# A change to a kernel

A Trainium2 kernel in raw Bass. Each change is traced through the code before it is run; then its result is given, and at the end why.

## The inputs

The reference program's inputs, by name, type and shape:

~~~text
x: float32 [128, 32, 128]
itok_B_0_15: int32 [128]
itok_B_0_8: int32 [128]
L0_cond_weights: float32 [16, 128, 128]
L0_cond_b: float32 [16, 128]
L0_ffn_w_router: float32 [16, 128]
L0_ffn_gate_up_proj: float32 [16, 128, 512]
L0_ffn_down_proj: float32 [16, 256, 128]
L0_ffn_w_gate: float32 [256, 128]
L0_ffn_w_up: float32 [256, 128]
L0_ffn_w_down: float32 [128, 256]
L1_cond_W1: float32 [10, 128, 32]
L1_cond_b1: float32 [10, 32]
L1_cond_W2: float32 [10, 32, 128]
L1_cond_b2: float32 [10, 128]
L1_cond_gamma: float32 [10, 128]
L1_cond_beta: float32 [10, 128]
L1_ffn_router_w: float32 [128, 8]
L1_ffn_w1: float32 [8, 128, 512]
L1_ffn_b1: float32 [8, 512]
L1_ffn_w2: float32 [8, 512, 128]
L1_ffn_b2: float32 [8, 128]
L1_ffn_sw1: float32 [128, 512]
L1_ffn_sb1: float32 [512]
L1_ffn_sw2: float32 [512, 128]
L1_ffn_sb2: float32 [128]
~~~

## The kernel

This version passes the check below. Parts that the changes do not touch are left out, as marked.

~~~python
import concourse.bass as bass
from concourse import mybir
from contextlib import ExitStack
def adaln_moe_two_layers(
    nc: bass.Bass,
    x: bass.AP,
    subj: bass.AP,
    lang: bass.AP,
    c0_w: bass.AP,
    c0_b: bass.AP,
    f0_router: bass.AP,
    f0_gate_up: bass.AP,
# ... lines 13 to 32 left out
):
# ... lines 34 to 41 left out
    P = 128
    T, H = x.shape
    B = subj.shape[1]
    S = T // B
    NSUB = c0_w.shape[0]
    E0, _, F0x2 = f0_gate_up.shape
# ... lines 48 to 51 left out
    E1, _, F1 = f1_w1.shape
# ... lines 53 to 60 left out
    NT = T // P
    G = 4
    NG = NT // G
# ... lines 64 to 67 left out
    NBLK = NT + E0 - 1
# ... lines 69 to 74 left out
    ROW = H + 2
# ... lines 76 to 96 left out
    with ctx:
        def sb(name, shape, dt=fp32):
            return ctx.enter_context(nc.sbuf_tensor(name, shape, dt))
        def sem(name):
            return ctx.enter_context(nc.semaphore(name))
        acc = sb("acc", [P, NT, H])
        featT = sb("featT", [P, T])
        disp = sb("disp", [P, NT, ROW])
# ... lines 105 to 123 left out
        w1l = [sb(f"w1l{k}", [P, F1], fp32r) for k in range(2)]
        w2r = [sb(f"w2r{k}", [P, C1, H]) for k in range(2)]
        assert NG == 8 and F1 == G * H
        lastY = [b[:, :, :] for b in y0g + nrm] + [b[:, :].rearrange("p (i h) -> p i h", h=H) for b in w1r]
        NX = GPE
        grp_x = [sb(f"grp_x{k}", [P, U, ROW]) for k in range(NX)]
        grp_y = [sb(f"grp_y{k}", [P, U, H]) for k in range(NX)]
        xh = [sb(f"xh{k}", [P, GP], fp32r) for k in range(2)]
        xl = [sb(f"xl{k}", [P, GP], fp32r) for k in range(2)]
        used = (2 * NG + 4 + 2) * GP + 10 * F1 + 2 * NX * ROW + 2 * NX * H + 4 * GP + 2 * NCH * P
        sb("spare", [P, NSUB * H + E0 * (C0 * H + 2 * F0x2) - used])
# ... lines 135 to 142 stand in the diff
        a_w1 = sb("a_w1", [P, NCH * P])
        a_w2 = sb("a_w2", [P, NCH, H])
        a_b1 = sb("a_b1", [P, NCH])
        sw1 = sb("sw1", [P, F1])
        sw2 = sb("sw2", [P, C1, H])
        sb1 = sb("sb1", [P, C1])
        sb2 = sb("sb2", [P, H])
        xT = [sb(f"xT{k}", [P, GP]) for k in range(2)]
        act = [sb(f"act{k}", [P, C1, GP]) for k in range(2)]
        sil = sb("sil", [P, C0, GP])
        b1r = [sb(f"b1r{k}", [P, C1]) for k in range(2)]
        b2r = [sb(f"b2r{k}", [P, H]) for k in range(2)]
        blk_x = [sb(f"blk_x{s}", [P, ROW]) for s in range(4)]
        act0, act1 = (a[:, C0:C1, :].rearrange("p c t -> p (c t)") for a in act)
        assert 4 * H + 2 * F0 <= (C1 - C0) * GP
        blk_y = [act0[:, s * H:(s + 1) * H] for s in range(4)]
        blk_i = [sb(f"blk_i{s}", [P, 1], i32) for s in range(8)]
        blk_xh = [sb(f"blk_xh{k}", [P, P], fp32r) for k in range(2)]
        blk_xl = [sb(f"blk_xl{k}", [P, P], fp32r) for k in range(2)]
        blk_s = [act0[:, 4 * H + k * F0:4 * H + (k + 1) * F0] for k in range(2)]
        blk_a = [act1[:, k * F0:(k + 1) * F0] for k in range(2)]
# ... lines 164 to 170 stand in the diff
        subjI = sb("subjI", [NSUB, B], i32)
        langI = sb("langI", [NLANG, B], i32)
        w0off = sb("w0off", [1, B], i32)
        rowI = sb("rowI", [P, 1], i32)
        rowF = sb("rowF", [P, 1])
        colL = sb("colL", [NLANG, NCH * P])
        other = sb("other", [NLANG, NCH * P], bf16)
        hot0 = sb("hot0", [NSUB, B])
        hot1 = sb("hot1", [NLANG, B])
        hot1b = sb("hot1b", [NLANG, B], bf16)
        c0bT = sb("c0bT", [P, B])
        gamT = sb("gamT", [P, B])
        betT = sb("betT", [P, B])
        RT = NT // 4
        assert RT % G == 0
        W = NT * E0
        assert W == NT * TOP_K * E1 and W == 512
        lg = sb("lg", [P, W])
# ... lines 189 to 194 left out
        before = sb("before", [P, E1], bf16)
        keep = sb("keep", [P, W])
        NR = NT // RT
        KQ = E0 * RT
        rst1 = sb("rst1", [P, KQ])
        rstL = sb("rstL", [P, E1 * NT])
        revE = sb("revE", [P, E0])
        baseE = sb("baseE", [P, E1])
        m1 = sb("m1", [P, NT])
        m3 = sb("m3", [P, NT])
        wk = sb("wk", [P, TOP_K, NT])
        wkB = sb("wkB", [P, NT])
        tokF = sb("tokF", [P, U])
        tokK = sb("tokK", [P, U])
        slotF = sb("slotF", [P, TOP_K, NT])
        slot = sb("slot", [P, TOP_K, NT], i32)
# ... lines 211 to 214 left out
        assert E0 * RT == KQ and 2 * E0 * NR + 8 * E0 + 2 * KQ == W
# ... lines 216 to 229 left out
        PS = [ctx.enter_context(nc.psum_tensor(f"PS{i}", [P, 512], fp32)) for i in range(8)]
# ... lines 231 to 243 left out
        poolk = sem("poolk")
        dch = sem("dch")
        dve_ready = sem("dve_ready")
        off_ready = sem("off_ready")
        pe_tab = sem("pe_tab")
        tab_done = sem("tab_done")
        pe_xt = sem("pe_xt")
        xT_done = sem("xT_done")
        pe_c = sem("pe_c")
        condA = sem("condA")
        pe_ht = sem("pe_ht")
# ... lines 255 to 261 stand in the diff
        pe_rank0 = sem("pe_rank0")
        slots0 = sem("slots0")
        blocks0 = sem("blocks0")
        scored = sem("scored")
        sc0 = [sem(f"sc0_{k}") for k in range(2)]
        rk0 = sem("rk0")
        bx_rows = sem("bx_rows")
        pe_bx = sem("pe_bx")
        pe_gu = sem("pe_gu")
        sil_done = sem("sil_done")
        act_done = sem("act_done")
# ... lines 273 to 290 left out
        b_xl = sem("b_xl")
        b_ws = sem("b_ws")
        b_w1 = sem("b_w1")
        b_rl = sem("b_rl")
        b_w2 = sem("b_w2")
        b_var = sem("b_var")
        b_std = sem("b_std")
        b_nb = sem("b_nb")
        b_nm = sem("b_nm")
        b_nt = sem("b_nt")
        b_xn = sem("b_xn")
# ... lines 302 to 308 stand in the diff
        mk1 = sem("mk1")
        pe_rank1 = sem("pe_rank1")
        slots1 = sem("slots1")
        codes0 = sem("codes0")
        codes1 = sem("codes1")
        sc1 = [[sem(f"sc1_{k}{h}") for h in range(2)] for k in range(2)]
        s_sp = sem("s_sp")
        s_hi = sem("s_hi")
        s_gu = sem("s_gu")
        s_sl = sem("s_sl")
        s_dn = sem("s_dn")
# ... lines 320 to 340 left out
        pool_turn = sem("pool_turn")
        block = ctx.enter_context(nc.Block())
        mm = nc.tensor.matmul
        def flat(a):
            return a.rearrange("p i h -> p (i h)")
        def at(ap, i):
            return ap[i] if isinstance(i, int) else ap[ds(i, 1)].squeeze(0)
        def residual(ops, eng, n):
            eng.wait_ge(y0_ld[n % 4], 16 * (n // 4 + 1))
            a = acc[:, n * G:(n + 1) * G, :]
            ops.tensor_tensor(a, a, y0g[n % 4][:, :, :], ALU.add).then_inc(x1_done, 1)
# ... lines 352 to 357 stand in the diff
            i0 = first_tiles[r]
            quarter = a[:, i0 // RT * RT * E1:(i0 // RT + 1) * RT * E1].rearrange("p (e i) -> p e i", i=RT)
            return quarter[:, :, i0 % RT:i0 % RT + round_tiles[r]]
        def split_rounds(n):
            return range(max(n - 3, 0) * (E0 // 2) // (NG - 2), max(n - 2, 0) * (E0 // 2) // (NG - 2))
        def tile(buf, i):
            return buf[:, i * P:(i + 1) * P]
        @block.sync
        def _(sp):
            sp.dma_start(acc[:, 0:G, :], x_g[0]).then_inc(x_ld[0], 16)
            sp.dma_start(w0off[:, :], subj).then_inc(ld_small, 16)
# ... lines 369 to 371 left out
            for dst, src in ((c0bs[:, :], c0_b), (gam[:, :], c1_gamma), (bet[:, :], c1_beta),
                             (rt0[:, :], f0_router), (rt1[:, :], f1_router)):
# ... lines 374 to 412 left out
            for k in range(2):
                sp.wait_ge(sc0[k], 16 * (NT // 2))
# ... lines 415 to 446 left out
            for k in range(TOP_K):
                for h in range(2):
                    sp.wait_ge(sc1[k][h], 16 * (NT // 2))
# ... lines 450 to 480 left out
        def _(pool):
            gp = nc.gpsimd
            gp.memset(ident[:, :], 0.0).then_inc(poolk, 1)
            pool.wait_ge(poolk, 1)
            gp.affine_select(out=ident[:, :], in_=ident[:, :], compare_op=ALU.not_equal, fill=1.0,
# ... lines 486 to 494 left out
            gp.memset(rst1[:, :].rearrange("p (e i) -> p e i", i=RT)[:, :, 0:1], 0.0).then_inc(poolk, 1)
            gp.memset(rstL[:, :].rearrange("p (e i) -> p e i", i=NT)[:, :, 0:1], 0.0).then_inc(poolk, 1)
# ... lines 497 to 510 left out
            gp.tensor_copy(disp[:, :, H:H + 1], codes[:, :].unsqueeze(2)).then_inc(codes0, 1)
            pool.wait_ge(zero0, 16 * (NBLKP // 4))
            pool.wait_ge(codes0, 1)
            for t in range(NT):
                if t % RT == 0:
                    pool.wait_ge(slots0, t // RT + 1)
                    pool.wait_ge(scored, t // RT + 1)
                    pool.wait_ge(tok_done, (t + RT) // G)
                gp.indirect_dma_start(rows0, bass.IndirectOffsetOnAxis(ap=slot[:, 0, t:t + 1], axis=0),
                                      disp[:, t, :], None, bounds_check=NBLKP * P - 1,
# ... lines 521 to 536 left out
            HT = NT // 2
            for k in range(TOP_K):
                for t in range(NT):
                    if k == 0 and t in first_tiles:
                        r = first_tiles.index(t)
                        pool.wait_ge(slots1, r + 1)
                        pool.wait_ge(b_tk, (t + round_tiles[r]) // G)
# ... lines 544 to 547 left out
                    gp.indirect_dma_start(rows1, bass.IndirectOffsetOnAxis(ap=slot[:, k, t:t + 1], axis=0),
                                          disp[:, t, :], None, bounds_check=E1 * CAP - 1,
# ... lines 550 to 571 left out
        def _(eng):
            sc = nc.scalar
            def cp(dst, src):
                return sc.activation(dst, src, ACT.Copy)
            eng.dma_start(c0w[:, :].rearrange("p (s h) -> p s h", s=NSUB),
                          c0_w.rearrange("s p h -> p s h")).then_inc(ld_c0w, 16)
            eng.preload_act_table(ACT.Sigmoid)
            def copy_x(n):
                eng.wait_ge(pe_xt, n + 1)
                cp(xT[n % 2][:, :], PS[0][:, :]).then_inc(xT_done, 1)
            def sigmoid(r):
                eng.wait_ge(mx0, r + 1)
                sc.activation(disp[:, r * RT:(r + 1) * RT, H + 1], m1[:, r * RT:(r + 1) * RT],
                              ACT.Sigmoid).then_inc(scored, 1)
            copy_x(0)
            for n in range(NG + 1):
                if n < NG:
                    if n + 1 < NG:
                        copy_x(n + 1)
                    if n >= 3 and n % 2 == 1:
                        sigmoid((n - 3) // 2)
                    for b in range(QB):
                        eng.wait_ge(pe_c, QB * n + b + 1)
# ... lines 595 to 603 stand in the diff
                            cp(w_guh[:, e * F0x2:(e + 1) * F0x2],
                               w_raw[:, e * F0x2:(e + 1) * F0x2]).then_inc(g_hi, 1)
            sigmoid(NR - 1)
            eng.preload_act_table(ACT.Silu)
            def shared0_silu(n):
                for c in range(C0):
                    eng.wait_ge(pe_gu, 2 * C0 * n + 2 * c + 1)
                    if n >= 1:
                        eng.wait_ge(act_done, C0 * (n - 1) + c + 1)
                    sc.activation(sil[:, c, :], PS[2 * c][:, :], ACT.Silu).then_inc(sil_done, 1)
            for n in range(NG - NLATE):
                shared0_silu(n)
            def copy_xT(j, k):
                eng.wait_ge(e_xt, j + 1)
                cp(blk_xh[k][:, :], PS[5 + k][:, 0:P]).then_inc(e_xc, 1)
            def silu(j, k, s):
                eng.wait_ge(e_gu, j + 1)
                sc.activation(blk_s[k][:, :], PS[k][:, 0:F0], ACT.Silu,
                              scale=blk_x[s][:, H + 1:H + 2]).then_inc(e_sl, 1)
            def copy_aT(j, k):
                eng.wait_ge(e_ta, j + 1)
                cp(blk_aT[k][:, :], PS[2 + k][:, 0:F0]).then_inc(e_at, 1)
# ... lines 626 to 633 left out
                act_stage(j, j % 2, j % 4, first=j == 0)
            with eng.Fori(0, NBLKP // 4 - 2) as it:
                for s in range(4):
                    act_stage(it * 4 + (4 + s), s % 2, s)
            for j in range(NBLKP - 4, NBLKP):
                act_stage(j, j % 2, j % 4, last=j == NBLKP - 1)
            copy_aT(NBLKP - 1, (NBLKP - 1) % 2)
            for n in range(NG - NLATE, NG):
                shared0_silu(n)
            eng.wait_ge(ld_l1, 16 * (2 * (NCH - 1) + 8))
            def copy_x1(n):
# ... lines 645 to 653 stand in the diff
                    eng.wait_ge(b_w2, NG)
                    if n >= 2:
                        eng.wait_ge(s_dn, n - 1)
                    sc.activation(act[n % 2][:, c, :], PS[c][:, :], ACT.Silu,
                                  bias=sb1[:, c:c + 1]).then_inc(s_sl, 1)
            def split_high(n):
                eng.wait_ge(b_xn, n + 1)
                eng.wait_ge(b_w1, NCH * min(NG - 1 + n, NG))
                if n >= 2:
                    eng.wait_ge(s_gu, C1 * (n - 1))
                cp(xh[n % 2][:, :], featT[:, n * GP:(n + 1) * GP]).then_inc(s_hi, 1)
            copy_x1(0)
            for n in range(NG + 2):
# ... lines 667 to 669 left out
                    copy_x1(n + 1)
                if n < NG:
                    for c in range(NCH):
                        eng.wait_ge(b_w1, NCH * n + c + 1)
                        if n >= 2:
                            eng.wait_ge(b_w2, n - 1)
                        sc.activation(act[n % 2][0:KROWS[c], c, :], PS[1 + c][0:KROWS[c], :], ACT.Relu,
                                      bias=a_b1[0:KROWS[c], c:c + 1]).then_inc(b_rl, 1)
                if 1 <= n < NG + 1:
                    k = (n - 1) % 2
                    eng.wait_ge(b_var, n)
# ... lines 681 to 694 stand in the diff
            split_high(1)
            split_high(2)
            for n in range(1, NG):
                shared1_silu(n)
                if n + 2 < NG:
                    split_high(n + 2)
                if n == 2:
                    eng.wait_ge(ex_in, 1)
                    sc.activation(t1[:, 0:NT * E1], t1[:, 0:NT * E1], ACT.Exp).then_inc(ex_out, 1)
                    eng.preload_act_table(ACT.Silu)
            def q_copy(q, k):
                eng.wait_ge(q_xt, q + 1)
                cp(xh[k][:, 0:UP], PS[0][:, 0:UP]).then_inc(q_xc, 1)
            def q_silu(q, k, e, biases=None):
                if biases is not None:
                    eng.wait_ge(wb_ld[e], biases)
                for c in range(C1):
                    if c % 2 == 0:
                        eng.wait_ge(q_gu, q * (C1 // 2) + (c // 2 + 1))
# ... lines 714 to 722 left out
            with eng.Fori(0, E1 // 2 - 1) as it:
                for u in range(2 * GPE):
                    q_stage(it * (2 * GPE) + (1 + u), 1 + u, it * 48)
            def scale_second(g):
                eng.wait_ge(fy_ld[g], 16 * TOP_K)
# ... lines 728 to 744 left out
            for g in range(1, NG, 2):
                eng.wait_ge(fy_ld[g], 16 * (TOP_K + 1))
# ... lines 747 to 751 left out
        def _(dve):
# ... lines 753 to 779 left out
            def first_max(vals, ne, keys, out, i0, n):
                shape = [P, n, ne]
                w3 = lambda a: a[:, i0 * ne:(i0 + n) * ne].rearrange("p (i e) -> p i e", e=ne)
                top, best = m1[:, i0:i0 + n], m3[:, i0:i0 + n]
# ... lines 784 to 789 left out
            te = lambda a, ne: a.rearrange("p (i e) -> p i e", e=ne)
            et = lambda a, n: a.rearrange("p (e i) -> p e i", i=n)
            by_t = lambda a, n: a.rearrange("p (e i) -> p i e", i=n)
            def own(a, r):
                return et(a[:, r * KQ:(r + 1) * KQ], RT)
            def first_expert(r):
                first_max(lg, E0, t1, own(mask, r).rearrange("p e i -> p i e"), r * RT, RT)
# ... lines 797 to 800 left out
            over = [P, E0, RT]
            def read_rank(r):
# ... lines 803 to 805 left out
                link(v.tensor_tensor(et(rank, RT), et(PS[6][:, 2 * P:3 * P], RT), bc(total.unsqueeze(2), over), ALU.add))
                v.engine_nop().then_inc(rk0, 1)
            def page_slots(r):
# ... lines 809 to 823 left out
                if r > 0:
                    link(v.tensor_tensor(gap, at_old, at_new, ALU.subtract))
                    link(v.tensor_tensor(et(older, RT), et(rank, RT), bc(held.unsqueeze(2), over), ALU.is_lt))
                    link(v.tensor_tensor(et(older, RT), et(older, RT), bc(gap.unsqueeze(2), over), ALU.mult))
                    link(v.tensor_tensor(rank, rank, older, ALU.add))
                link(v.tensor_tensor(et(rank, RT), et(rank, RT), bc(at_new.unsqueeze(2), over), ALU.add))
                link(v.tensor_tensor(rank, rank, mask[:, r * KQ:(r + 1) * KQ], ALU.mult))
                link(v.tensor_reduce(slotF[:, 0, r * RT:(r + 1) * RT], by_t(rank, RT), AX.X, ALU.add))
                v.tensor_copy(slot[:, 0, r * RT:(r + 1) * RT], slotF[:, 0, r * RT:(r + 1) * RT]).then_inc(slots0, 1)
                link(v.tensor_tensor(startE[:, r * E0:(r + 1) * E0], end[:, :], fresh, ALU.subtract))
                if r == 0:
                    link(v.tensor_copy(at_old, at_new))
                elif r < NR - 1:
                    link(v.scalar_tensor_tensor(out=gap, in0=fresh, scalar=0.0, in1=gap, op0=ALU.is_gt, op1=ALU.mult))
                    link(v.tensor_tensor(at_old, at_old, gap, ALU.subtract))
            for n in range(NG + 1):
                if n >= 1:
                    m = n - 1
                    dve.wait_ge(pe_ht, n)
                    v.tensor_tensor(featT[:, m * GP:n * GP].rearrange("p (b s) -> p b s", s=S),
                                    PS[5][:, :].rearrange("p (b s) -> p b s", s=S),
# ... lines 845 to 850 stand in the diff
                if n == 0:
                    dve.wait_ge(pe_tab, 1)
                    link(v.tensor_copy(c0bT[:, :], PS[6][:, 0:B]))
                    link(v.tensor_copy(gamT[:, :], PS[6][:, B:2 * B]))
                    link(v.tensor_copy(betT[:, :], PS[6][:, 2 * B:3 * B]))
# ... lines 856 to 862 stand in the diff
            def glu0(n):
                for c in range(C0):
                    dve.wait_ge(sil_done, C0 * n + c + 1)
                    dve.wait_ge(pe_gu, 2 * C0 * n + 2 * c + 2)
                    if n >= 2:
                        dve.wait_ge(pe_dn, n - 1)
                    v.tensor_tensor(act[n % 2][:, c, :], PS[2 * c + 1][:, :], sil[:, c, :],
                                    ALU.mult).then_inc(act_done, 1)
            def add0(n):
                dve.wait_ge(pe_dn, n + 1)
# ... lines 873 to 878 stand in the diff
                                        op0=ALU.is_le, op1=ALU.mult))
            v.tensor_reduce(bexpF[:, :], rank[:, 0:NR * E0], AX.X, ALU.add).then_inc(bx_rows, 1)
            def low_half(e):
                cols = slice(e * F0x2, (e + 1) * F0x2)
                dve.wait_ge(g_hi, e + 1)
                v.tensor_tensor(w_gul[:, cols], w_raw[:, cols], w_guh[:, cols].bitcast(fp32),
                                ALU.subtract).then_inc(g_lo, 1)
            for n in range(1, NG - NLATE + 1):
                if n < NG - NLATE:
                    glu0(n)
# ... lines 889 to 937 left out
            for j in range(NBLKP - 2, NBLKP):
                result(j, j % 4, 16 * (j // 4))
            WE = NT * E1
            L3 = [P, NT, E1]
            def first_choices(r):
                i0 = first_tiles[r]
                cols = slice(i0 // RT * RT * E1, (i0 // RT + 1) * RT * E1)
                first_max(lg, E1, t2, round_of(mask, r).rearrange("p e i -> p i e"), i0, round_tiles[r])
                link(v.tensor_tensor_scan(seen[:, cols], rst1[:, 0:E1 * RT], mask[:, cols], 0.0, ALU.mult, ALU.add))
                v.engine_nop().then_inc(mk1, 1)
# ... lines 948 to 953 stand in the diff
                elif (i0 + n) % RT == 0:
                    link(v.tensor_tensor(before[:, :], before[:, :], last, ALU.add))
                pos = et(PS[4][:, 0:n * E1] if i0 + n == NT - G else PS[7][:, WE:WE + n * E1], n)
                link(v.scalar_tensor_tensor(out=round_of(keep, r), in0=pos, scalar=float(CAP), in1=round_of(mask, r),
                                            op0=ALU.is_lt, op1=ALU.mult))
                link(v.tensor_tensor(round_of(t3, r), pos, bc(baseE[:, :].unsqueeze(2), [P, E1, n]), ALU.add))
                v.engine_nop().then_inc(b_rk, 1)
                link(v.tensor_tensor(round_of(t3, r), round_of(t3, r), round_of(keep, r), ALU.mult))
                link(v.tensor_reduce(slotF[:, 0, i0:i0 + n], round_of(t3, r).rearrange("p e i -> p i e"), AX.X, ALU.add))
                v.tensor_scalar(slot[:, 0, i0:i0 + n], slotF[:, 0, i0:i0 + n], float(DROP), None,
# ... lines 964 to 970 left out
            def second_codes(h):
                half = slice(h * (NT // 2), (h + 1) * (NT // 2))
                dve.wait_ge(sc1[0][h], 16 * (NT // 2))
                v.tensor_scalar(disp[:, half, H:H + 1], codes[:, half].unsqueeze(2), float(-T), None,
                                ALU.add).then_inc(codes1, 1)
            def split_features(n):
# ... lines 977 to 979 left out
                f = featT[:, n * GP:(n + 1) * GP]
# ... lines 981 to 984 left out
            residual(v, dve, 0)
            glu0(NG - 1)
            x1_low(0)
            residual(v, dve, 1)
            add0(NG - 2)
            for n in range(NG + 3):
                if n == NG:
                    split_features(0)
                if n + 1 < NG:
                    x1_low(n + 1)
# ... lines 995 to 1000 stand in the diff
                    k = m % 2
                    dve.wait_ge(b_w2, n)
                    dve.wait_ge(x1_done, n)
                    if m >= 2:
                        dve.wait_ge(b_nt, m - 1)
                    link(v.tensor_tensor(nrm[k][:, :, :], PS[4][:, :].rearrange("p (i h) -> p i h", h=H),
                                         acc[:, m * G:(m + 1) * G, :], ALU.add))
                    for i in range(G):
                        ins = v.bn_stats(bn6[:, i, :], nrm[k][:, i, :])
                    link(ins)
# ... lines 1011 to 1013 left out
                if 2 <= n < NG + 2:
                    g = n - 2
                    dve.wait_ge(b_nt, g + 1)
                    f3 = featT[:, g * GP:(g + 1) * GP].rearrange("p (b s) -> p b s", s=S)
                    link(v.tensor_tensor(f3, PS[5][:, :].rearrange("p (b s) -> p b s", s=S),
                                         bc(gamT[:, g * GB:(g + 1) * GB].unsqueeze(2), [P, GB, S]), ALU.mult))
                    v.tensor_tensor(f3, f3, bc(betT[:, g * GB:(g + 1) * GB].unsqueeze(2), [P, GB, S]),
                                    ALU.add).then_inc(b_xn, 1)
                if 1 <= n < NG + 1:
                    dve.wait_ge(b_std, n)
                    link(v.reciprocal(rstd[k][:, :], rstd[k][:, :]))
                    v.scalar_tensor_tensor(out=nmr[k][:, :], in0=mv[:, :, 0], scalar=-1.0, in1=rstd[k][:, :],
                                           op0=ALU.mult, op1=ALU.mult).then_inc(b_nb, 1)
                if n == NG + 2:
                    first_slots(NR1 - 2)
# ... lines 1029 to 1035 stand in the diff
            def add1(n):
                dve.wait_ge(s_dn, n + 1)
                a = acc[:, n * G:(n + 1) * G, :]
                link(v.scalar_tensor_tensor(out=a, in0=PS[4][:, :].rearrange("p (i h) -> p i h", h=H),
                                            scalar=SHARED_SCALE, in1=a, op0=ALU.mult, op1=ALU.add))
                v.tensor_tensor(a, a, bc(sb2[:, :].unsqueeze(1), [P, G, H]), ALU.add).then_inc(s_ac, 1)
            second_codes(0)
            first_slots(NR1 - 1)
            parts = lambda a: a.rearrange("p (r e i) -> p r i e", e=E1, i=RT)
            rie = lambda a: a.rearrange("p (r i e) -> p r i e", e=E1, i=RT)
            link(v.tensor_tensor(te(t1[:, 0:WE], E1), te(lg[:, 0:WE], E1), bc(m1[:, :].unsqueeze(2), L3), ALU.subtract))
# ... lines 1047 to 1049 left out
            first_max(t2, E1, t1, by_t(mask[:, WE:2 * WE], NT), 0, NT)
# ... lines 1051 to 1056 left out
            link(v.tensor_tensor(et(t1[:, 0:WE], NT), et(PS[5][:, 0:WE], NT), bc(cnt1[:, :].unsqueeze(2), [P, E1, NT]),
# ... lines 1058 to 1061 left out
            link(v.tensor_tensor(et(t3[:, two], NT), et(t1[:, 0:WE], NT), bc(baseE[:, :].unsqueeze(2), [P, E1, NT]),
                                 ALU.add))
            link(v.tensor_tensor(t3[:, two], t3[:, two], keep[:, two], ALU.mult))
            link(v.tensor_reduce(slotF[:, 1, :], by_t(t3[:, two], NT), AX.X, ALU.add))
            v.tensor_scalar(slot[:, 1, :], slotF[:, 1, :], float(DROP), None, ALU.add).then_inc(slots1, 1)
            split_features(2)
            link(v.tensor_reduce(m1[:, :], te(lg[:, 0:WE], E1), AX.X, ALU.max))
            v.tensor_tensor(te(t1[:, 0:WE], E1), te(lg[:, 0:WE], E1), bc(m1[:, :].unsqueeze(2), L3),
# ... lines 1070 to 1076 left out
            link(v.tensor_reduce(m1[:, :], te(t1[:, 0:WE], E1), AX.X, ALU.add))
            link(v.reciprocal(m1[:, :], m1[:, :]))
            link(v.tensor_tensor(te(lg[:, 0:WE], E1), te(t1[:, 0:WE], E1), bc(m1[:, :].unsqueeze(2), L3), ALU.mult))
            add1(2)
            split_features(5)
            link(v.tensor_tensor(rie(t2[:, 0:WE]), parts(keep[:, 0:WE]), rie(lg[:, 0:WE]), ALU.mult))
            link(v.tensor_tensor(te(t2[:, WE:2 * WE], E1), by_t(keep[:, WE:2 * WE], NT), te(lg[:, 0:WE], E1), ALU.mult))
# ... lines 1084 to 1087 left out
            link(v.tensor_tensor(wk[:, :, :], wk[:, :, :], bc(m1[:, :].unsqueeze(1), [P, TOP_K, NT]), ALU.mult))
            of_last = lambda k: te(t2[:, k * WE:(k + 1) * WE], E1)[:, :, E1 - 1]
# ... lines 1090 to 1182 left out
        def _(pe):
            def tr(dst, src, k=P):
                return nc.tensor.transpose(dst, src, ident[0:k, 0:k])
            def x_in(n):
# ... lines 1187 to 1189 left out
                for i in range(G):
                    last = tr(tile(PS[0], i), acc[:, n * G + i, :])
                last.then_inc(pe_xt, 1)
            def keep_busy(bank, n):
                for _ in range(n):
                    mm(bank[:, :], ident[:, :], zrow[:, 0:512], start=True, stop=True)
            def rank0(r):
# ... lines 1197 to 1200 left out
                pe.wait_ge(lg_done, min(2 * r + 2, NG))
                mm(PS[6][:, 2 * P:3 * P], tri[:, :], mask[:, both], start=True, stop=False)
                mm(PS[6][:, 2 * P:3 * P], ones_b[:, :], seen[:, both], start=False, stop=True)
                mm(PS[6][:, 3 * P:3 * P + E0], ones_b[:, :],
                   seen[:, both].rearrange("p (e i) -> p e i", i=RT)[:, :, RT - 1],
# ... lines 1206 to 1217 left out
            for n in range(NG + 1):
                if n + 1 < NG:
                    x_in(n + 1)
                if n >= 1:
                    pe.wait_ge(condA, QB * n)
                    if n == 1:
                        pe.wait_ge(tab_done, 1)
                    else:
                        pe.wait_ge(hT_done, n - 1)
                    for i in range(G):
                        last = tr(tile(PS[5], i), condS[:, i, :])
                    last.then_inc(pe_ht, 1)
                if n < NG:
                    pe.wait_ge(xT_done, n + 1)
                    offs = ahead.pop(0)
                    if n == 0:
# ... lines 1234 to 1239 stand in the diff
                            last = mm(PS[1 + b][0:S, i * H:(i + 1) * H],
                                      xT[n % 2][:, t * S:(t + 1) * S], c0w[:, ds(offs[t], H)],
                                      start=True, stop=True)
                        last.then_inc(pe_c, 1)
                if n == 0:
                    pe.wait_ge(dve_ready, 2)
                    pe.wait_ge(ld_tab, 16 * 7)
                    mm(PS[6][:, 0:B], c0bs[:, :], hot0[:, :], start=True, stop=True)
                    mm(PS[6][:, B:2 * B], gam[:, :], hot1[:, :], start=True, stop=True)
                    mm(PS[6][:, 2 * B:3 * B], bet[:, :], hot1[:, :], start=True, stop=True).then_inc(pe_tab, 1)
                if n >= 1:
                    m = n - 1
                    pe.wait_ge(hT_done, n)
                    if m >= 1:
                        pe.wait_ge(lg_done, m)
                        pe.wait_ge(tok_done, m)
# ... lines 1256 to 1267 stand in the diff
                for c in range(C0):
                    for w, b in ((shg, 2 * c), (shu, 2 * c + 1)):
                        if n >= 1:
                            pe.wait_ge(act_done, C0 * (n - 1) + c + 1)
                        mm(PS[b][:, :], w[:, c * P:(c + 1) * P], featT[:, n * GP:(n + 1) * GP],
                           start=True, stop=True).then_inc(pe_gu, 1)
            def shared0_down(n):
                pe.wait_ge(act_done, C0 * (n + 1))
                if n >= 1:
                    pe.wait_ge(acc0, n)
                for i in range(G):
                    for c in range(C0):
                        last = mm(tile(PS[4], i), tile(act[n % 2][:, c, :], i), shd[:, c, :],
                                  start=c == 0, stop=c == C0 - 1)
# ... lines 1282 to 1287 stand in the diff
                if n == 2:
                    pe.wait_ge(bx_rows, 1)
                    pe.wait_ge(rk0, NR)
                    mm(PS[6][0:1, 0:NBLKP], bexpF[:, :], ident[:, 0:NBLKP], start=True, stop=True).then_inc(pe_bx, 1)
                shared0_down(n - 1)
            shared0_down(NG - NLATE - 1)
            def x_tr(j, s, turn, k):
                pe.wait_ge(bx_ld[s], turn * 16 + 16)
                tr(PS[5 + k][:, 0:P], blk_x[s][:, 0:H]).then_inc(e_xt, 1)
            def gate_up(j, k, off):
                pe.wait_ge(e_xl, j + 1)
                high, low = (w[:, ds(off, F0x2)] for w in (w_guh, w_gul))
                mm(PS[k][:, :], blk_xh[k][:, :], high, start=True, stop=False)
                mm(PS[k][:, :], blk_xh[k][:, :], low, start=False, stop=False)
                mm(PS[k][:, :], blk_xl[k][:, :], high, start=False, stop=True).then_inc(e_gu, 1)
            def a_tr(j, k):
                pe.wait_ge(e_ac, j + 1)
                for c in range(C0):
                    last = tr(tile(PS[2 + k], c), tile(blk_a[k], c))
                last.then_inc(e_ta, 1)
            def down(j, k, off, first=False):
# ... lines 1309 to 1311 left out
                for c in range(C0):
                    last = mm(PS[4 if k == 0 else 7][:, 0:H], blk_aT[k][:, c * P:(c + 1) * P],
# ... lines 1314 to 1326 left out
            pe.wait_ge(tok_done, NG)
# ... lines 1328 to 1352 left out
            def x1_in(n):
                pe.wait_ge(x1_done, n + 1)
                if n >= 1:
                    pe.wait_ge(b_xl, n)
                for i in range(G):
                    last = tr(tile(PS[0], i), acc[:, n * G + i, :])
                last.then_inc(b_xt, 1)
            WE = NT * E1
            def rank1(r):
                i0, n = first_tiles[r], round_tiles[r]
                half = i0 + n == NT - G
                pos = PS[4][:, 0:n * E1] if half else PS[7][:, WE:WE + n * E1]
# ... lines 1365 to 1370 stand in the diff
                if r:
                    last = mm(pos, ones_b[:, :], before[:, :].unsqueeze(2).to_broadcast([P, E1, n]),
                              start=False, stop=True)
                last.then_inc(pe_rank1, 1)
            def shared1_up(n, k, chunks=range(C1)):
                pe.wait_ge(s_sp, n + 1)
                for c in chunks:
                    if not (isinstance(n, int) and n == 0):
                        pe.wait_ge(s_sl, n * C1 - C1 + (c + 1))
                    high, low = sw1h[:, c * P:(c + 1) * P], sw1l[:, c * P:(c + 1) * P]
                    mm(PS[c][:, :], high, xh[k][:, :], start=True, stop=False)
                    mm(PS[c][:, :], high, xl[k][:, :], start=False, stop=False)
                    mm(PS[c][:, :], low, xh[k][:, :], start=False, stop=True).then_inc(s_gu, 1)
# ... lines 1384 to 1391 left out
            for n in range(NG + 3):
# ... lines 1393 to 1401 left out
                if n < NG:
# ... lines 1403 to 1405 left out
                    for c in range(NCH):
                        cols = slice(c * P, (c + 1) * P)
                        mm(PS[1 + c][:, :], a_w1h[:, cols], xh[n % 2][:, :], start=True, stop=False)
                        mm(PS[1 + c][:, :], a_w1l[:, cols], xh[n % 2][:, :], start=False, stop=False)
                    pe.wait_ge(b_xl, n + 1)
                    for c in range(NCH):
                        cols = slice(c * P, (c + 1) * P)
                        mm(PS[1 + c][:, :], a_w1h[:, cols], xl[n % 2][:, :], start=False, stop=False)
                        mm(PS[1 + c][:, :].rearrange("p (b s) -> p b s", s=S), other[:, cols],
                           hot1b[:, n * GB:(n + 1) * GB].unsqueeze(2).to_broadcast([NLANG, GB, S]),
                           start=False, stop=True).then_inc(b_w1, 1)
                if 1 <= n < NG + 1:
# ... lines 1418 to 1423 left out
                    for i in range(G):
                        if i == 2 and n - 4 in last_groups[:-2]:
                            rank1(last_groups.index(n - 4))
                        for c in range(NCH):
                            last = mm(tile(PS[4], i), tile(act[m % 2][0:KROWS[c], c, :], i),
# ... lines 1429 to 1432 left out
                if 2 <= n < NG + 2:
                    m = n - 2
                    pe.wait_ge(b_nm, m + 1)
                    if m >= 1:
                        pe.wait_ge(b_xn, m)
                    for i in range(G):
                        last = tr(tile(PS[5], i), nrm[m % 2][:, i, :])
                    last.then_inc(b_nt, 1)
                if n >= 3:
                    m = n - 3
# ... lines 1443 to 1461 stand in the diff
                mm(PS[6][:, 0:E1], ones_b[:, :], before[:, :], start=True, stop=True)
                mm(PS[5][:, 0:WE], tri[:, :], mask[:, WE:2 * WE], start=True, stop=False)
                mm(PS[5][:, 0:WE], ones_b[:, :], seen[:, WE:2 * WE], start=False, stop=True).then_inc(pe_rank1, 1)
            def shared1_down(n, k):
                pe.wait_ge(s_sl, n * C1 + C1)
                if not (isinstance(n, int) and n == 0):
                    pe.wait_ge(s_ac, n)
                for i in range(G):
                    if isinstance(n, int) and n == 0 and i == G // 2:
                        rank_second()
                    for c in range(C1):
                        last = mm(tile(PS[4], i), tile(act[k][:, c, :], i), sw2[:, c, :],
# ... lines 1474 to 1483 left out
            def q_tr(k, turn):
                pe.wait_ge(gx_ld[k], turn * 16 + 16)
                for u in range(U):
                    last = tr(tile(PS[0], u), grp_x[k][:, u, 0:H])
                last.then_inc(q_xt, 1)
            def q_up(q, k, e):
                for c in range(C1):
                    y = PS[1 + k * (C1 // 2) + c // 2][:, (c % 2) * UP:(c % 2 + 1) * UP]
                    high, low = (w[e][:, c * P:(c + 1) * P] for w in (w1h, w1l))
                    mm(y, high, xh[k][:, 0:UP], start=True, stop=False)
                    mm(y, high, xl[k][:, 0:UP], start=False, stop=False)
                    last = mm(y, low, xh[k][:, 0:UP], start=False, stop=True)
                    if c % 2 == 1:
                        last.then_inc(q_gu, 1)
            def q_down(q, k, e, first=False):
# ... lines 1499 to 1501 left out
                for u in range(U):
                    for c in range(C1):
                        last = mm(PS[5 + k][:, u * P:(u + 1) * P], act[k][:, c, u * P:(u + 1) * P],
# ... lines 1505 to 1578 left out
~~~

## The check

Each version is built for the chip and then run in the instruction-level simulator with its race detector on. The run must end, and the outputs must be finite and agree with the reference within bounds. A version can fail by a data race, a semaphore race, a deadlock, NaN or inf, wrong values, a read of memory that it has not written, or a refusal by the build. The simulator fills memory that was never written with NaN and refuses most reads of bytes that still belong to an earlier tile. The race detector takes semaphore waits and drains, with what follows from them, as order. Queue order serves between TensorE's matmuls and transposes, except in the row-tile case below; on another engine it does not order a compute instruction's write after an earlier compute instruction's read, whatever the distance. It also counts as data races, when nothing orders them, two engines on one PSUM bank and 32-partition quadrant, reads included; two matmuls from different row tiles of one tiling mode into one bank and quadrant; and two Pool instructions in which different Q7 cores both read or both write the same 16 partitions, the cores being counted from each operand's start partition. A wait on an engine's compute instruction covers its earlier compute instructions. Most reads of SBUF or PSUM bytes last written under another tensor's name are refused, padding included.

## Change 1, to the kernel above

~~~diff
--- before.py
+++ after.py
@@ -135,8 +135,8 @@
         shg = sb("shg", [P, F0])
         shu = sb("shu", [P, F0])
         shd = sb("shd", [P, C0, H])
-        rt0 = sb("rt0", [P, E0])
-        rt1 = sb("rt1", [P, E1])
+        routers = sb("routers", [P, E0 + P + E1])
+        rt0, ident, rt1 = routers[:, 0:E0], routers[:, E0:E0 + P], routers[:, E0 + P:E0 + P + E1]
         c0bs = sb("c0bs", [NSUB, H])
         gam = sb("gam", [NLANG, H])
         bet = sb("bet", [NLANG, H])
@@ -164,7 +164,6 @@
         blk_aT = [act1[:, (2 + k) * F0:(3 + k) * F0] for k in range(2)]
         grp_i = [sb(f"grp_i{k}", [P, U], i32) for k in range(2 * NX)]
         zrow = sb("zrow", [P, 1032])
-        ident = sb("ident", [P, P])
         tri = sb("tri", [P, P], bf16)
         ones_b = sb("ones_b", [P, P], bf16)
         codes = sb("codes", [P, NT])
@@ -255,7 +254,6 @@
         hT_done = sem("hT_done")
         pe_l = sem("pe_l")
         lg_done = sem("lg_done")
-        pe_tok = sem("pe_tok")
         tok_done = sem("tok_done")
         mx0 = sem("mx0")
         mk0 = sem("mk0")
@@ -302,7 +300,6 @@
         b_lg = sem("b_lg")
         b_lc = sem("b_lc")
         b_rk = sem("b_rk")
-        b_bt = sem("b_bt")
         b_tk = sem("b_tk")
         ex_in = sem("ex_in")
         ex_out = sem("ex_out")
@@ -352,6 +349,7 @@
         round_tiles = [RT] * (NT // RT - 3) + [G] * (3 * RT // G)
         first_tiles = [sum(round_tiles[:r]) for r in range(len(round_tiles))]
         NR1 = len(round_tiles)
+        LAST4 = NT * E1 + RT * E1
         last_groups = [(i0 + n) // G - 1 for i0, n in zip(first_tiles, round_tiles)]
         assert RT == 2 * G and NG == 8
         def round_of(a, r):
@@ -595,9 +593,10 @@
                         cp(condS[b * S:(b + 1) * S, :, :],
                            PS[1 + b][0:S, :].rearrange("p (i h) -> p i h", h=H)).then_inc(condA, 1)
                 if n >= 1:
-                    eng.wait_ge(pe_tok, n)
-                    cp(disp[:, (n - 1) * G:n * G, 0:H],
-                       PS[7][:, :].rearrange("p (i h) -> p i h", h=H)).then_inc(tok_done, 1)
+                    eng.wait_ge(lg_done, n)
+                    cp(disp[:, (n - 1) * G:n * G - 1, 0:H],
+                       PS[7][:, 0:(G - 1) * (E0 + P)].rearrange("p (i w) -> p i w", w=E0 + P)[:, :, E0:E0 + P])
+                    cp(disp[:, n * G - 1, 0:H], PS[6][:, E0:E0 + P]).then_inc(tok_done, 1)
                     for r in split_rounds(n):
                         eng.wait_ge(g_ld[r], 16)
                         for e in (2 * r, 2 * r + 1):
@@ -645,9 +644,10 @@
                 eng.wait_ge(b_xt, n + 1)
                 cp(xh[n % 2][:, :], PS[0][:, :]).then_inc(b_xc, 1)
             def copy_rows(m):
-                eng.wait_ge(b_bt, m + 1)
-                cp(disp[:, m * G:(m + 1) * G, 0:H],
-                   PS[6][:, :].rearrange("p (i h) -> p i h", h=H)).then_inc(b_tk, 1)
+                eng.wait_ge(b_lc, m + 1)
+                cp(disp[:, m * G:(m + 1) * G - 1, 0:H],
+                   PS[6][:, 0:(G - 1) * (P + E1)].rearrange("p (i w) -> p i w", w=P + E1)[:, :, 0:P])
+                cp(disp[:, (m + 1) * G - 1, 0:H], PS[7][:, LAST4:LAST4 + P]).then_inc(b_tk, 1)
             def shared1_silu(n):
                 for c in range(C1):
                     eng.wait_ge(s_gu, C1 * n + c + 1)
@@ -681,14 +681,14 @@
                     sc.activation(rstd[k][:, :], mv[:, :, 1], ACT.Sqrt, bias=epsc[:, :]).then_inc(b_std, 1)
                 if n == NG + 1:
                     shared1_silu(0)
-                if 3 <= n:
-                    copy_rows(n - 3)
                 if 1 <= n < NG + 1:
                     eng.wait_ge(b_nb, n)
                     for i in range(G):
                         ins = sc.activation(nrm[k][:, i, :], nrm[k][:, i, :], ACT.Identity,
                                             scale=rstd[k][:, i:i + 1], bias=nmr[k][:, i:i + 1])
                     ins.then_inc(b_nm, 1)
+                if 3 <= n:
+                    copy_rows(n - 3)
                 if n == NG:
                     eng.preload_act_table(ACT.Silu)
             copy_rows(NG - 1)
@@ -845,6 +845,7 @@
                                     bc(c0bT[:, m * GB:n * GB].unsqueeze(2), [P, GB, S]),
                                     ALU.add).then_inc(hT_done, 1)
                 if n >= 3 and n % 2 == 1:
+                    dve.wait_ge(tok_done, n - 1)
                     read_rank((n - 3) // 2)
                 if n >= 3 and n % 2 == 1:
                     page_slots((n - 3) // 2)
@@ -856,7 +857,9 @@
                     v.engine_nop().then_inc(tab_done, 1)
                 if n >= 1:
                     dve.wait_ge(pe_l, n)
-                    v.tensor_copy(lg[:, m * G * E0:n * G * E0], PS[6][:, 0:G * E0]).then_inc(lg_done, 1)
+                    v.tensor_copy(te(lg[:, m * G * E0:(n * G - 1) * E0], E0),
+                                  te(PS[7][:, 0:(G - 1) * (E0 + P)], E0 + P)[:, :, 0:E0])
+                    v.tensor_copy(lg[:, (n * G - 1) * E0:n * G * E0], PS[6][:, 0:E0]).then_inc(lg_done, 1)
                     if n * G % RT == 0:
                         dve.wait_ge(lg_done, n)
                         first_expert(n * G // RT - 1)
@@ -873,6 +876,7 @@
                 a = acc[:, n * G:(n + 1) * G, :]
                 v.tensor_tensor(a, a, PS[4][:, :].rearrange("p (i h) -> p i h", h=H), ALU.add).then_inc(acc0, 1)
             glu0(0)
+            dve.wait_ge(tok_done, NG)
             read_rank(NR - 1)
             page_slots(NR - 1)
             link(v.scalar_tensor_tensor(out=rank[:, 0:NR * E0], in0=startE, scalar=blkF[:, 0:1], in1=stepE,
@@ -948,6 +952,8 @@
             def first_slots(r):
                 i0, n = first_tiles[r], round_tiles[r]
                 dve.wait_ge(pe_rank1, r + 1)
+                if i0 + n == NT:
+                    dve.wait_ge(b_tk, NG)
                 last = round_of(seen, r)[:, :, n - 1]
                 if r == 0:
                     link(v.tensor_copy(before[:, :], last))
@@ -995,6 +1001,7 @@
                 if n == 0:
                     add0(NG - 1)
                 if n - 4 in last_groups[:-2]:
+                    dve.wait_ge(b_tk, n - 3)
                     first_slots(last_groups.index(n - 4))
                 if 1 <= n < NG + 1:
                     m = n - 1
@@ -1029,7 +1036,10 @@
                 if n >= 3:
                     m = n - 3
                     dve.wait_ge(b_lg, m + 1)
-                    v.tensor_copy(lg[:, m * G * E1:(m + 1) * G * E1], PS[7][:, 0:G * E1]).then_inc(b_lc, 1)
+                    v.tensor_copy(te(lg[:, m * G * E1:((m + 1) * G - 1) * E1], E1),
+                                  te(PS[6][:, 0:(G - 1) * (P + E1)], P + E1)[:, :, P:P + E1])
+                    v.tensor_copy(lg[:, ((m + 1) * G - 1) * E1:(m + 1) * G * E1],
+                                  PS[7][:, LAST4 + P:LAST4 + P + E1]).then_inc(b_lc, 1)
                     if (m + 1) * G in first_tiles[1:] + [NT]:
                         dve.wait_ge(b_lc, m + 1)
                         first_choices((first_tiles[1:] + [NT]).index((m + 1) * G))
@@ -1234,6 +1244,7 @@
                         pe.wait_ge(ld_c0w, 16)
                     for b in range(QB):
                         if b == 1 and n >= 3 and n % 2 == 1:
+                            pe.wait_ge(tok_done, n - 1)
                             rank0((n - 3) // 2)
                         for i in range(G):
                             t = i * QB + b
@@ -1256,12 +1267,9 @@
                     if n >= 3:
                         pe.wait_ge(rk0, min((n - 1) // 2, NR - 1))
                     for i in range(G):
-                        last = mm(PS[6][:, i * E0:(i + 1) * E0], tile(featT, m * G + i), rt0[:, :],
-                                  start=True, stop=True)
+                        out = PS[7][:, i * (E0 + P):(i + 1) * (E0 + P)] if i < G - 1 else PS[6][:, 0:E0 + P]
+                        last = mm(out, tile(featT, m * G + i), routers[:, 0:E0 + P], start=True, stop=True)
                     last.then_inc(pe_l, 1)
-                    for i in range(G):
-                        last = tr(tile(PS[7], i), tile(featT, m * G + i))
-                    last.then_inc(pe_tok, 1)
                 if n + 2 < NG:
                     ahead.append(subject_offsets(n + 2))
             def shared0_up(n):
@@ -1282,6 +1290,7 @@
                 last.then_inc(pe_dn, 1)
             pe.wait_ge(ld_sh0, 48)
             shared0_up(0)
+            pe.wait_ge(tok_done, NG)
             rank0(NR - 1)
             for n in range(1, NG - NLATE):
                 shared0_up(n)
@@ -1365,6 +1374,7 @@
                 pos = pos.rearrange("p (e i) -> p e i", i=n)
                 pe.wait_ge(mk1, r + 1)
                 if not half:
+                    pe.wait_ge(b_tk, (i0 + n) // G)
                     pe.wait_ge(b_lc, (i0 + n) // G)
                 mm(pos, tri[:, :], round_of(mask, r), start=True, stop=False)
                 last = mm(pos, ones_b[:, :], round_of(seen, r), start=False, stop=r == 0)
@@ -1443,19 +1453,15 @@
                     pe.wait_ge(b_xn, m + 1)
                     if m >= 1:
                         pe.wait_ge(b_lc, m)
+                        pe.wait_ge(b_tk, m)
                         if m > last_groups[0]:
                             pe.wait_ge(b_rk, sum(g < m for g in last_groups[:-2]))
                     for i in range(G):
-                        last = mm(PS[7][:, i * E1:(i + 1) * E1], tile(featT, m * G + i), rt1[:, :],
-                                  start=True, stop=True)
+                        out = PS[6][:, i * (P + E1):(i + 1) * (P + E1)] if i < G - 1 else PS[7][:, LAST4:LAST4 + P + E1]
+                        last = mm(out, tile(featT, m * G + i), routers[:, E0:E0 + P + E1], start=True, stop=True)
                     last.then_inc(b_lg, 1)
                     if n == NG + 2:
                         rank1(NR1 - 2)
-                    if m >= 1:
-                        pe.wait_ge(b_tk, m)
-                    for i in range(G):
-                        last = tr(tile(PS[6], i), tile(featT, m * G + i))
-                    last.then_inc(b_bt, 1)
             def rank_second():
                 pe.wait_ge(b_tk, NG)
                 pe.wait_ge(mk1, NR1 + 1)
~~~

### Trace

1. Hunks, in order.
- Allocation: `rt0`, `ident`, `rt1` become column slices of one tensor `routers`.
- Semaphores `pe_tok` and `b_bt` go; `LAST4` is added.
- ACT, layer 0: the row copy waits `lg_done`, reads PS[7] (three tiles) and `PS[6][:, E0:E0 + P]`.
- ACT `copy_rows`: waits `b_lc`, reads PS[6] and PS[7] at `LAST4`; the call moves after the `b_nm` block.
- DVE: waits on `tok_done` and `b_tk` before rank reads; logits copied from both banks.
- PE: waits on `tok_done` and `b_tk` before `rank0`, `rank1` and the layer-1 router; one matmul against `routers` replaces matmul plus transpose.

2. Numbers. NG = 8, G = 4, NT = 32, RT = 8, NR = 4. `W == 512` gives E0 = 16; `2 * E0 * NR + 8 * E0 + 2 * KQ` = 128 + 128 + 256 agrees. TOP_K·E1 = 16, and `wk` with two choices gives E1 = 8, WE = 256. `round_tiles` = [8,4,4,4,4,4,4], `first_tiles` = [0,8,12,16,20,24,28], `last_groups` = [1,2,3,4,5,6,7], NR1 = 7. LAST4 = 256 + 64 = 320.

3. Shapes and overlap. Layer 0: three tiles of 144 columns fill PS[7] 0:432, and the fourth fills PS[6] 0:144, below the `rank0` columns 256:400. Layer 1: three tiles of 136 fill PS[6] 0:408, the fourth PS[7] 320:456; `rank1` uses PS[7] 256:320 at most (n = 8). No output leaves its bank. `featT_tile.T @ ident` equals the former transpose, in the order [rt0, ident] and [ident, rt1] that the readers' slices expect. All operands are fp32, and `ident[0:k, 0:k]` slices the same columns.

4. Who writes `routers` before the first read? Pool writes `ident` columns, SP's DMA writes `rt0` and `rt1`, disjoint columns under one name. Layer 0 reads 0:144 only. PE has read `ident` from `x_in(0)` onward, and `pe.wait_ge(ld_tab, 16 * 7)` at n = 0 precedes the router matmul. The semaphore of the router DMAs lies in left-out lines.

5. Does `start=True` spoil an open group? Every router matmul is a single start/stop group, and `rank0`'s and `rank1`'s groups are issued whole on PE, so none is open when bits clear. The Trainium skill, "PSUM — Partial Sum Buffer", states that the first matmul clears bits and leaves data, so finished neighbours stay readable.

6. Layer 0, PS[6] and PS[7], by trips. Router group m = n−1 waits `lg_done` ≥ m and `tok_done` ≥ m, so both readers of group m−1 have finished. DVE reads after `pe_l` ≥ n; ACT after `lg_done` ≥ n, which rides on DVE's second copy and covers the first. For m = 0, the table copies out of PS[6] precede `tab_done`, waited at n = 1.
`rank0` at n = 3, 5, 7 writes PS[6]: the earlier readers are group n−2, counted as `tok_done` = n−1, which the new wait demands. `read_rank` at DVE trip n waits the same n−1. ACT's next read needs `lg_done` ≥ n, later in that DVE trip. The router at PE trip n waits `rk0` ≥ (n−1)//2: 1 at n = 3, 3 at n = 7 and 8. `rank0(3)` and `read_rank(3)` wait `tok_done` ≥ 8. The `bexpF` matmul waits `rk0` ≥ 4 and follows on PE. All ordered.

7. A cycle in layer 0? PE at n = 3, b = 1 needs `tok_done` 2, from ACT trip 2. That needs `lg_done` 2 (DVE trip 2, from `pe_l` 2, PE trip 2) and `copy_x(3)` (`pe_xt` 4, from `x_in(3)` in PE trip 2). ACT trip 3 runs `sigmoid(0)` on `mx0` 1 from DVE trip 2. DVE trip n needs `pe_ht` n and, on odd n, `rank0` before `lg_done` n; both are issued in PE trip n ahead of the router. ACT trip n's copy blocks only `condA` of trip n+1, which PE needs in trip n+2. Every wait points backwards.

8. Layer 1, router group m at PE trip m+3. It waits `b_lc` ≥ m and `b_tk` ≥ m; `copy_rows(m−1)` runs at ACT trip m+2, after `b_lc` m from DVE trip m+2. `rank1(r)` for r = 0..4 runs at PE trip n = r+5, waiting `b_tk` ≥ (i0+n)//G = 2, 3, 4, 5, 6. The last router issued is group n−4 = 1..5, whose copy gives `b_tk` = n−3 = 2..6. The counts match. `first_slots(r)` at DVE trip n waits `b_tk` ≥ n−3; the next router (m = n−3) waits `b_rk` ≥ the count of g < m in [1..5]: 1 at m = 2, 5 at m = 6 and 7. ACT's following read waits `b_lc` m+1, later in that DVE trip.

9. A cycle from the moved call? ACT trip n: `b_std` n, wait `b_nb` n, `b_nm` n, then wait `b_lc` n−2. DVE trip n gives `b_nb` n before waiting `b_lg` n−2. PE trip n needs `b_nm` n−1, `b_xn` n−2 (DVE trip n−1) and `b_tk` n−3 (ACT trip n−1). At n = 5 `rank1(0)` precedes `b_w2` and needs `b_tk` 2 from the end of ACT trip 4, which needs only trip-4 work; `mk1` 1 comes from DVE trip 4. DVE trip 5's `first_slots(0)` then proceeds. No cycle.

10. Tail. ACT trip 9 runs `shared1_silu(0)` before `copy_rows(6)`. PE router m = 7 at trip 10 now waits `b_tk` 7 before `b_lg` 8. `shared1_silu(0)` needs `s_gu` from `shared1_up(0)`, whose call sites are left out. The removed `pe.wait_ge(b_tk, m)` stood in the same trip 10 with the same value behind the same silu, so all of `shared1_up(0)` is issued before that trip's router block and the new position adds no dependence on later PE work. `copy_rows(6)` needs `b_lc` 7 from DVE trip 9, which needs `b_lg` 7 from PE trip 9.
DVE trip 10 runs `first_slots(5)` before `b_lg` 8; `rank1(5)` follows router 7 on PE, writes PS[4], and needs `mk1` 6 from DVE trip 9. `copy_rows(7)` then follows `b_lc` 8. `rank_second` waits `b_tk` 8 before writing PS[6]; `rank1(6)` waits `b_tk` 8, and `first_slots(6)` waits it too.

11. Removed waits. `b_bt` implied that PE had finished the transposes; `b_lc` implies the router matmuls, the same PE position. Layer 0's `tok_done` 8 still precedes the expert stage through `pe.wait_ge(tok_done, NG)`. Does layer 1's first router write collide with expert-stage readers of PS[6] and PS[7]? Both banks were written at that point before, at most one block later for PS[6], with no wait added in between at m = 0. The paired copies on ACT and DVE write disjoint destinations, and the increment on the second covers the first. Later readers of `lg` wait `lg_done` or `b_lc`; later writes of `disp` columns H and H+1 are disjoint.

12. Weighing. No traced access is unordered and no wait cycle appears. The riskiest new access is ACT's read of `PS[7][:, LAST4:LAST4 + P]`, in the bank shared with `rank1` and `first_slots`; `pe.wait_ge(b_tk, (i0 + n) // G)` and `dve.wait_ge(b_tk, n - 3)` close it. Residual risk lies in the left-out tail lines. The version is expected to pass.

Verdict before the run: it passes the check (chance of passing: 80 in 100).

### Result

The version passed the check.

## Why change 1 passed

A near version failed with a data race:

~~~text
PsumBankConflict: PSUM bank conflict (core 0): Activation READ(PS7) and the earlier DVE READ(PS7) both use PSUM bank 7, partitions 0-31, and nothing orders them: the earlier instruction is DVE instruction #22 and engine Activation is only synchronized with DVE instructions through #21.
Prior Instruction I-1959 : DVE TensorCopy wait:S[pe_l]>=1 out=[dt.float32@lg_set:[[512, 128], [1, 48]]] in=[dt.float32@PS7_set:[[512, 128], [144, 3], [1, 16]]] 
Current Instruction I-1016 : ACT Activation wait:S[pe_l]>=1 out=[dt.float32@disp_set:[[4160, 128], [130, 3], [1, 128]]] in=[dt.float32@PS7_set+16:[[512, 128], [144, 3], [1, 128]], 0, 1, 0] func=ActivationFunctionType.Copy 
~~~

From that version to this one (the hunks that bear on the fault; 10 others are left out):

~~~diff
--- before.py
+++ after.py
@@ -594,5 +594,5 @@
                            PS[1 + b][0:S, :].rearrange("p (i h) -> p i h", h=H)).then_inc(condA, 1)
                 if n >= 1:
-                    eng.wait_ge(pe_l, n)
+                    eng.wait_ge(lg_done, n)
                     cp(disp[:, (n - 1) * G:n * G - 1, 0:H],
                        PS[7][:, 0:(G - 1) * (E0 + P)].rearrange("p (i w) -> p i w", w=E0 + P)[:, :, E0:E0 + P])
@@ -645,5 +645,5 @@
                 cp(xh[n % 2][:, :], PS[0][:, :]).then_inc(b_xc, 1)
             def copy_rows(m):
-                eng.wait_ge(b_lg, m + 1)
+                eng.wait_ge(b_lc, m + 1)
                 cp(disp[:, m * G:(m + 1) * G - 1, 0:H],
                    PS[6][:, 0:(G - 1) * (P + E1)].rearrange("p (i w) -> p i w", w=P + E1)[:, :, 0:P])
~~~

The merged matmul against `routers` puts logits and token rows into one PSUM bank, so DVE and ACT now read the same bank. The deciding rule is stated in the check and in the Trainium skill, "PSUM — Partial Sum Buffer": two engines on one bank and 32-partition quadrant collide, reads against reads and disjoint columns included.

In the near version both readers waited only on the producer. The message shows I-1959 (DVE, `PS7` pattern `[144, 3], [1, 16]`, the logits) and I-1016 (ACT, `PS7_set+16`, `[144, 3], [1, 128]`, the rows), each with `wait:S[pe_l]>=1`. The columns are disjoint, the bank is 7 for both, and nothing orders them.

This version has `eng.wait_ge(lg_done, n)` in that place. `lg_done` rides on DVE's second copy, out of `PS[6][:, 0:E0]`, and by the check's rule a wait on it covers the earlier PS[7] copy. ACT therefore reads both banks after DVE. The next router group waits `lg_done` ≥ m and `tok_done` ≥ m before it writes again.

`eng.wait_ge(b_lc, m + 1)` in `copy_rows` does the same for layer 1, where `b_lg` would likely have given the same conflict on PS[6] and PS[7] (not run). The skill page records such collisions on trn2 as an error with wrong data; the simulator pass settles nothing about the chip.

The trace in hindsight. One clause is false: step 7 says ACT trip n's copy blocks only `condA` of trip n+1, but it also holds back all later ACT work, among it `copy_x(n + 2)`, whose `xT_done` n+3 PE waits for in trip n+2; that wait points backwards too, so the conclusion stands. Step 6 decided it: "ACT after `lg_done` ≥ n, which rides on DVE's second copy and covers the first" is the order the near version lacked; step 8 closed layer 1 through `b_lc`. Step 12 named the layer-1 read at `LAST4` as riskiest, while the near version failed on layer 0's PS[7]. Step 4 (the router DMAs' semaphore) and step 10 (call sites of `shared1_up(0)`) rested on left-out lines. Step 8 placed `rank1(4)` in PE trip 9, but the printed call stands under `if 1 <= n < NG + 1` and reaches only r = 0..3; the call for r = 4 is left out. Step 2 guessed TOP_K = 2. Step 11 closed the first layer-1 router write by comparison with the earlier code, without a printed wait. The pass shows that none of these doubts hid a fault in the simulator.

To carry over. When a change merges two matmul outputs into one PSUM bank that ScalarE and VectorE both read in the same 32-partition quadrant, check that one reader is ordered after the other by semaphore waits or drains, or by what follows from them (here a wait on the other's completion semaphore), since a shared wait on the producer alone leaves the two reads unordered even on disjoint columns. Repeat the check for every other writer and reader of that bank.
